# Per-sample adapter with layer norm and residual, then conditional linear with residual

A Trainium2 kernel in raw Bass, and a series of changes to it. Each change is traced through the code, then its result is given.

Each of the five engines runs its own instruction stream over 32 samples, two per loop trip, and the streams are ordered only by semaphores, whose awaited counts inside the steps come from `Step.count` and `Step.pairs`. For each sample the Tensor engine transposes `x` into `x_bank`, runs the up and down products of the adapter, transposes the normalised rows into `n_bank`, and runs the linear product into `o_bank`. Scalar and GpSimd/Vector split operands into a high and a low part so that three matmuls form each product, and GpSimd adds the identity to the diagonal blocks of `W` so that the second residual comes out of the product itself. The work is pipelined: step s handles the adapter of sample s, the turn of sample s-1 and the linear product and store of sample s-2, with many buffers doubled by sample parity. The banks `x_bank[0]` and `x_bank[1]` serve twice per sample, first for the transposes of `x` and then as `down_bank[1]` and `down_bank[2]`.

## The reference

~~~python
import numpy as np
import jax
import jax.numpy as jnp
def _softmax(x, axis=-1):
    return jax.nn.softmax(x, axis=axis)
def _gelu(x):
    return jax.nn.gelu(x, approximate=True)
def _silu(x):
    return jax.nn.silu(x)
def _sigmoid(x):
    return jax.nn.sigmoid(x)
def _layernorm(x, axis=-1, eps=1e-05):
    m = jnp.mean(x, axis=axis, keepdims=True)
    v = jnp.var(x, axis=axis, keepdims=True)
    return (x - m) / jnp.sqrt(v + eps)
def _scatter_add(tgt, idx, src, axis=0):
    return tgt.at[idx].add(src)
def _segment_sum(src, seg, n):
    return jax.ops.segment_sum(src, seg, n)
kernel_name = 'mk_cond_resid_d2_seqx_r2_25264b'
def setup_inputs(seed: int=0):
    np.random.seed(seed)
    _w = jnp.asarray
    def _rec_inputs():
        import jax
        import jax.numpy as jnp
        _rk = jax.random.key(seed)
        x = -7.109e-05 + 0.9999 * jax.random.normal(jax.random.fold_in(_rk, 1), (32, 512, 512), jnp.float32)
        _lenS = 512 - jax.random.randint(jax.random.fold_in(_rk, 7), (32,), 0, max(1, 512 // 4) + 1, jnp.int32)
        _lenS2 = 512 - jax.random.randint(jax.random.fold_in(_rk, 8), (32,), 0, max(1, 512 // 4) + 1, jnp.int32)
        itok_B_0_8 = jax.random.randint(jax.random.fold_in(_rk, 11), (32,), 0, 9, jnp.int32)
        itok_B_0_30 = jax.random.randint(jax.random.fold_in(_rk, 12), (32,), 0, 31, jnp.int32)
        return (x, itok_B_0_8, itok_B_0_30)
    x, itok_B_0_8, itok_B_0_30 = _rec_inputs()
    def _L0_cond_setup():
        import jax, jax.numpy as jnp
        import numpy as np
        LN_EPS = 1e-05
        key = jax.random.key(seed)
        ks = jax.random.split(key, 8)
        B, S, H, A, L = (32, 1024, 512, 128, 10)
        return {'hidden_states': jax.random.normal(ks[0], (B, S, H), dtype=jnp.float32), 'language_ids': jax.random.randint(ks[1], (B,), 0, L, dtype=jnp.int64), 'W1': jax.random.normal(ks[2], (L, H, A), dtype=jnp.float32) * (1.0 / np.sqrt(H)), 'b1': jnp.zeros((L, A), dtype=jnp.float32), 'W2': jax.random.normal(ks[3], (L, A, H), dtype=jnp.float32) * (1.0 / np.sqrt(A)), 'b2': jnp.zeros((L, H), dtype=jnp.float32), 'gamma': jnp.ones((L, H), dtype=jnp.float32), 'beta': jnp.zeros((L, H), dtype=jnp.float32)}
    _L0_cond_all = _L0_cond_setup()
    _L0_cond_in = {k: v for k, v in _L0_cond_all.items() if k in ('W1', 'b1', 'W2', 'b2', 'gamma', 'beta')}
    del _L0_cond_all
    def _L1_cond_setup():
        import jax, jax.numpy as jnp
        import numpy as np
        C, I, O = (32, 512, 512)
        B, T = (64, 256)
        key = jax.random.key(seed)
        kx, kc, kw, kb = jax.random.split(key, 4)
        x = jax.random.normal(kx, (B, T, I), dtype=jnp.float32)
        cat_ids = jax.random.randint(kc, (B,), 0, C)
        W = 0.02 * jax.random.normal(kw, (C, I, O), dtype=jnp.float32)
        b = jnp.zeros((C, O), dtype=jnp.float32)
        return {'x': x, 'cat_ids': cat_ids, 'W': W, 'b': b}
    _L1_cond_all = _L1_cond_setup()
    _L1_cond_in = {k: v for k, v in _L1_cond_all.items() if k in ('W', 'b')}
    del _L1_cond_all
    return {'x': x, 'itok_B_0_8': itok_B_0_8, 'itok_B_0_30': itok_B_0_30, 'L0_cond_W1': _L0_cond_in['W1'], 'L0_cond_b1': _L0_cond_in['b1'], 'L0_cond_W2': _L0_cond_in['W2'], 'L0_cond_b2': _L0_cond_in['b2'], 'L0_cond_gamma': _L0_cond_in['gamma'], 'L0_cond_beta': _L0_cond_in['beta'], 'L1_cond_W': _L1_cond_in['W'], 'L1_cond_b': _L1_cond_in['b']}
def reference(x, itok_B_0_8, itok_B_0_30, L0_cond_W1, L0_cond_b1, L0_cond_W2, L0_cond_b2, L0_cond_gamma, L0_cond_beta, L1_cond_W, L1_cond_b):
    import jax
    import jax.numpy as jnp
    def _L0_cond_ref(hidden_states, language_ids, W1, b1, W2, b2, gamma, beta):
        import jax, jax.numpy as jnp
        import numpy as np
        LN_EPS = 1e-05
        w1 = W1[language_ids]
        w2 = W2[language_ids]
        h = jnp.einsum('bsh,bha->bsa', hidden_states, w1) + b1[language_ids][:, None, :]
        h = jax.nn.relu(h)
        adapted = jnp.einsum('bsa,bah->bsh', h, w2) + b2[language_ids][:, None, :]
        x = hidden_states + adapted
        mean = jnp.mean(x, axis=-1, keepdims=True)
        var = jnp.mean(jnp.square(x - mean), axis=-1, keepdims=True)
        normed = (x - mean) * jax.lax.rsqrt(var + LN_EPS)
        return normed * gamma[language_ids][:, None, :] + beta[language_ids][:, None, :]
    def _L1_cond_ref(x, cat_ids, W, b):
        import jax, jax.numpy as jnp
        import numpy as np
        C, I, O = (32, 512, 512)
        B, T = (64, 256)
        selected_W = W[cat_ids]
        selected_b = b[cat_ids]
        if x.ndim == 2:
            return jnp.einsum('bi,bio->bo', x, selected_W) + selected_b
        return jnp.einsum('bti,bio->bto', x, selected_W) + selected_b[:, None, :]
    x = x + _L0_cond_ref(x, itok_B_0_8, L0_cond_W1, L0_cond_b1, L0_cond_W2, L0_cond_b2, L0_cond_gamma, L0_cond_beta)
    x = x + _L1_cond_ref(x, itok_B_0_30, L1_cond_W, L1_cond_b)
    return x
_drawn_inputs = setup_inputs
def setup_inputs(seed=0):
    import zlib
    import numpy as np
    out = dict(_drawn_inputs(seed))
    spreads = {'L0_cond_b1': (0.0, 0.1),
     'L0_cond_b2': (0.0, 0.1),
     'L0_cond_gamma': (1.0, 0.2),
     'L0_cond_beta': (0.0, 0.1),
     'L1_cond_b': (0.0, 0.1)}
    factors = {}
    for name, (base, spread) in spreads.items():
        noise = np.random.default_rng([zlib.crc32(name.encode()), seed]).standard_normal(out[name].shape)
        drawn = base * np.exp(spread * noise) if base else spread * noise
        out[name] = jnp.asarray(drawn.astype(out[name].dtype))
    for name, factor in factors.items():
        out[name] = (out[name] * factor).astype(out[name].dtype)
    return out
~~~

## The kernel

This version passes the check below.

~~~python
import concourse.bass as bass
from concourse import mybir
from contextlib import ExitStack
class Step:
    def __init__(self, h, p):
        self.h, self.p = h, p
    def sample(self, back):
        return 2 * self.h + (self.p - back)
    def pairs(self, back):
        return self.h + (self.p - back) // 2
    def count(self, per, back, more):
        return (2 * per) * self.h + (per * (self.p - back) + more)
    def since(self, k):
        return 2 * self.h + self.p >= k if isinstance(self.h, int) else k <= 2
def adapter_then_conditional_linear(nc, x, lang_ids, cat_ids, W1, b1, W2, b2, gamma, beta, W, b, out):
    F32 = mybir.dt.float32
    F32R = mybir.dt.float32r
    I32 = mybir.dt.int32
    ALU = mybir.AluOpType
    ACT = mybir.ActivationFunctionType
    S, T, H = x.shape
    L, _, A = W1.shape
    G = W.shape[0]
    P = 128
    NT = T // P
    NC = H // P
    NP = 2 * NC + 1
    EPS = 1e-5
    assert A == P and NT == 4 and NC == 4 and S % 2 == 0
    x_rows = x.rearrange("s (p t) h -> s p t h", t=NT)
    out_rows = out.rearrange("s (p t) h -> s p t h", t=NT)
    w1_rows = W1.rearrange("l (c p) a -> l p c a", p=P)
    w_rows = W.rearrange("g (c p) o -> g p c o", p=P)
    ctx = ExitStack()
    with ctx:
        def sb(name, shape, dt=F32):
            return ctx.enter_context(nc.sbuf_tensor(name, shape, dt))
        def bank(name):
            return ctx.enter_context(nc.psum_tensor(name, [P, 512], F32))
        def sem(name):
            return ctx.enter_context(nc.semaphore(name))
        x_tok = [sb(f"x_tok{i}", [P, NT, H]) for i in range(2)]
        w1_raw = [sb(f"w1_raw{i}", [P, NC, A]) for i in range(2)]
        w2_raw = [sb(f"w2_raw{i}", [P, H]) for i in range(2)]
        w_raw = [sb(f"w_raw{i}", [P, NC, H]) for i in range(2)]
        b2_bc = [sb(f"b2_bc{i}", [P, H]) for i in range(2)]
        b_bc = [sb(f"b_bc{i}", [P, H]) for i in range(2)]
        params = [sb(f"params{i}", [P, NP]) for i in range(2)]
        xT_hi = sb("xT_hi", [P, NC, T], F32R)
        xT_lo = sb("xT_lo", [P, NC, T], F32R)
        xT_beta = [sb(f"xT_beta{i}", [P, NC, T]) for i in range(2)]
        w1_hi = [sb(f"w1_hi{i}", [P, NC, A], F32R) for i in range(2)]
        w1_lo = [sb(f"w1_lo{i}", [P, NC, A], F32R) for i in range(2)]
        w2_hi = [sb(f"w2_hi{i}", [P, H], F32R) for i in range(2)]
        w2_lo = [sb(f"w2_lo{i}", [P, H], F32R) for i in range(2)]
        hT_hi = sb("hT_hi", [P, T], F32R)
        hT_lo = sb("hT_lo", [P, T], F32R)
        y = sb("y", [P, NT, H])
        y_sum = sb("y_sum", [P, NT])
        neg_mean = sb("neg_mean", [P, NT])
        sq_sum = sb("sq_sum", [P, NT])
        std = sb("std", [P, NT])
        r0 = sb("r0", [P, NT])
        var_eps = sb("var_eps", [P, NT])
        newton = sb("newton", [P, NT])
        newton2 = sb("newton2", [P, NT])
        rstd = sb("rstd", [P, NT])
        neg_mean_rstd = sb("neg_mean_rstd", [P, NT])
        norm = sb("norm", [P, NT, H])
        x1T_hi = [sb(f"x1T_hi{i}", [P, NC, T], F32R) for i in range(2)]
        x1T_lo = [sb(f"x1T_lo{i}", [P, NC, T], F32R) for i in range(2)]
        w_hi = [sb(f"w_hi{i}", [P, NC, H], F32R) for i in range(2)]
        w_lo = [sb(f"w_lo{i}", [P, NC, H], F32R) for i in range(2)]
        out_half = [sb(f"out_half{i}", [P, NT // 2, H]) for i in range(2)]
        ident = sb("ident", [P, P])
        eps = sb("eps", [P, 1])
        spare = sb("spare", [P, 3])
        ids = sb("ids", [1, 2, S], I32)
        param_rows = sb("param_rows", [L * NP, P])
        param_table = sb("param_table", [P, L, NP])
        x_bank = [bank(f"x_bank{i}") for i in range(2)]
        n_bank = [bank(f"n_bank{i}") for i in range(2)]
        d_bank = [bank(f"d_bank{i}") for i in range(2)]
        down_bank = [d_bank[1], x_bank[0], x_bank[1], d_bank[0]]
        o_bank = [bank(f"o_bank{i}") for i in range(2)]
        setup_in = sem("setup_in")
        x_in = [sem(f"x_in{i}") for i in range(2)]
        adapter_in = [sem(f"adapter_in{i}") for i in range(2)]
        params_in = [sem(f"params_in{i}") for i in range(2)]
        w_in = [sem(f"w_in{i}") for i in range(2)]
        b_in = [sem(f"b_in{i}") for i in range(2)]
        stored = [sem(f"stored{i}") for i in range(2)]
        table_turned = sem("table_turned")
        xT_done = sem("xT_done")
        up_done = sem("up_done")
        down_done = sem("down_done")
        nT_done = sem("nT_done")
        linear_done = sem("linear_done")
        w12_hi_done = sem("w12_hi_done")
        xT_copied = sem("xT_copied")
        norm_act_done = sem("norm_act_done")
        x1_hi_done = sem("x1_hi_done")
        w_hi_done = sem("w_hi_done")
        relu_done = sem("relu_done")
        h_hi_done = sem("h_hi_done")
        sq_done = sem("sq_done")
        std_done = sem("std_done")
        table_done = sem("table_done")
        xT_lo_done = sem("xT_lo_done")
        norm_dve_done = sem("norm_dve_done")
        x1_done = sem("x1_done")
        x1_lo_done = sem("x1_lo_done")
        h_lo_done = sem("h_lo_done")
        y_done = sem("y_done")
        mean_done = sem("mean_done")
        stat_done = sem("stat_done")
        rstd_only_done = sem("rstd_only_done")
        rstd_done = sem("rstd_done")
        out_done = sem("out_done")
        ident_done = sem("ident_done")
        w12_lo_done = sem("w12_lo_done")
        diag_done = sem("diag_done")
        x_b2_done = sem("x_b2_done")
        w_lo_done = sem("w_lo_done")
        OUT_CREDIT = 2
        STORE_CREDIT = 16
        block = ctx.enter_context(nc.Block())
        @block.sync
        def _(sp):
            sp.dma_start(ids[0:1, 0, :], lang_ids.rearrange("(o s) -> o s", o=1)).then_inc(setup_in, 16)
            sp.dma_start(ids[0:1, 1, :], cat_ids.rearrange("(o s) -> o s", o=1)).then_inc(setup_in, 16)
            def sample_id(which, s, count):
                return sp.value_load(ids[0:1, which, bass.ds(s, 1)], min_val=0, max_val=count - 1)
            def load_x(s, p):
                sp.dma_start(x_tok[p][:, :, :], x_rows[bass.ds(s, 1)].rearrange("o p t h -> p (o t) h")
                             ).then_inc(x_in[p], 16)
            def load_adapter(lang, p):
                sp.dma_start(w1_raw[p][:, :, :], w1_rows[bass.ds(lang, 1)].rearrange("o p c a -> p (o c) a")
                             ).then_inc(adapter_in[p], 16)
                sp.dma_start(w2_raw[p][:, :], W2[bass.ds(lang, 1)].rearrange("o a h -> (o a) h")
                             ).then_inc(adapter_in[p], 16)
                sp.dma_start(b2_bc[p][:, :], b2[bass.ds(lang, 1)].to_broadcast([P, H])
                             ).then_inc(adapter_in[p], 16)
            def load_params(lang, p):
                sp.dma_start(params[p][:, :], param_table[:, bass.ds(lang, 1), :].rearrange("p o n -> p (o n)")
                             ).then_inc(params_in[p], 16)
            def load_w(g, p):
                sp.dma_start(w_raw[p][:, :, :], w_rows[bass.ds(g, 1)].rearrange("o p c h -> p (o c) h")
                             ).then_inc(w_in[p], 16)
            def load_b(g, p):
                sp.dma_start(b_bc[p][:, :], b[bass.ds(g, 1)].to_broadcast([P, H])).then_inc(b_in[p], 16)
            def store(k, back, half):
                sp.wait_ge(out_done, k.count(NT, back, 2 * half + 2 + OUT_CREDIT))
                dst = out_rows[bass.ds(k.sample(back), 1)].rearrange("o p t h -> p (o t) h")
                sp.dma_start(dst[:, 2 * half:2 * half + 2, :], out_half[half][:, :, :]
                             ).then_inc(stored[half], 16)
            def step(h, p, loads=True, w_load=True, turn=True, linear=True):
                k, q = Step(h, p), 1 - p
                if w_load:
                    cat_w = sample_id(1, k.sample(0), G)
                if turn:
                    cat_b = sample_id(1, k.sample(1), G)
                if loads:
                    lang = sample_id(0, k.sample(-1), L)
                    if k.since(1):
                        sp.wait_ge(y_done, k.count(NT, 0, 0))
                    load_x(k.sample(-1), q)
                    load_adapter(lang, q)
                if turn:
                    if k.since(2):
                        sp.wait_ge(out_done, k.count(NT, 2, OUT_CREDIT))
                    load_b(cat_b, q)
                if linear:
                    store(k, 2, 0)
                if loads:
                    if k.since(1):
                        sp.wait_ge(x1_done, k.count(NC, 0, 0))
                    load_params(lang, q)
                if w_load:
                    if k.since(2):
                        sp.wait_ge(w_lo_done, k.count(1, 1, 0))
                    load_w(cat_w, p)
                if linear:
                    store(k, 2, 1)
            sp.wait_ge(setup_in, 32)
            lang0 = sample_id(0, 0, L)
            load_x(0, 0)
            load_adapter(lang0, 0)
            for rows, at in ((gamma, 0), (beta, L * NC)):
                sp.dma_start(param_rows[at:at + L * NC, :], rows.rearrange("l (c p) -> (l c) p", p=P)
                             ).then_inc(setup_in, 16)
            sp.dma_start(param_rows[2 * L * NC:L * NP, :], b1).then_inc(setup_in, 16)
            sp.wait_ge(table_done, 3)
            load_params(lang0, 0)
            step(0, 0, turn=False, linear=False)
            step(0, 1, linear=False)
            with sp.Fori(1, S // 2 - 1) as h:
                step(h, 0)
                step(h, 1)
            step(S // 2 - 1, 0)
            step(S // 2 - 1, 1, loads=False)
            for p in range(2):
                step(S // 2, p, loads=False, w_load=False, turn=p == 0)
            for half in range(2):
                sp.wait_ge(stored[half], 16 * S + STORE_CREDIT)
        @block.gpsimd
        def _(pool):
            pool.memset(ident[:, :], 0.0).then_inc(ident_done, 1)
            pool.memset(eps[:, :], EPS).then_inc(ident_done, 1)
            pool.wait_ge(ident_done, 2)
            pool.affine_select(out=ident[:, :], in_=ident[:, :], compare_op=ALU.not_equal, fill=1.0,
                               base=0, pattern=[[-1, P]], channel_multiplier=1).then_inc(ident_done, 1)
            def split_w12(k, back, p):
                pool.wait_ge(w12_hi_done, k.count(2, back, 1))
                pool.tensor_tensor(w1_lo[p][:, :, :], w1_raw[p][:, :, :], w1_hi[p][:, :, :].bitcast(F32),
                                   ALU.subtract).then_inc(w12_lo_done, 1)
                pool.wait_ge(w12_hi_done, k.count(2, back, 2))
                pool.tensor_tensor(w2_lo[p][:, :], w2_raw[p][:, :], w2_hi[p][:, :].bitcast(F32),
                                   ALU.subtract).then_inc(w12_lo_done, 1)
            def step(h, p, adapter=True, turn=True, follow=True):
                k, q = Step(h, p), 1 - p
                if turn:
                    pool.wait_ge(w_in[q], 16 * k.pairs(1) + 16)
                    raw = w_raw[q][:, :, :]
                    blocks = bass.AP(raw.tensor, raw.offset, [[NC * H, P], [H + P, NC], [1, P]])
                    pool.tensor_tensor(blocks, blocks,
                                       ident[:, :].rearrange("p (o n) -> p o n", o=1).to_broadcast([P, NC, P]),
                                       ALU.add).then_inc(diag_done, 1)
                if adapter:
                    pool.wait_ge(xT_done, k.count(NC, 0, NC))
                    for t in range(NT):
                        pool.tensor_tensor(x_tok[p][:, t, :], x_tok[p][:, t, :], b2_bc[p][:, :],
                                           ALU.add).then_inc(x_b2_done, 1)
                if turn:
                    for c in range(NC):
                        pool.wait_ge(w_hi_done, k.count(NC, 1, c + 1))
                        ins = pool.tensor_tensor(w_lo[q][:, c, :], w_raw[q][:, c, :],
                                                 w_hi[q][:, c, :].bitcast(F32), ALU.subtract)
                    ins.then_inc(w_lo_done, 1)
                if follow:
                    split_w12(k, -1, q)
            pool.wait_ge(ident_done, 3)
            split_w12(Step(0, 0), 0, 0)
            step(0, 0, turn=False)
            step(0, 1)
            with pool.Fori(1, S // 2 - 1) as h:
                step(h, 0)
                step(h, 1)
            step(S // 2 - 1, 0)
            step(S // 2 - 1, 1, follow=False)
            step(S // 2, 0, adapter=False, follow=False)
        @block.scalar
        def _(act):
            def split_w12(k, back, p):
                act.wait_ge(adapter_in[p], 48 * k.pairs(back) + 48)
                if k.since(2 + back):
                    act.wait_ge(down_done, k.count(NT, back + 1, 0))
                act.activation(w1_hi[p][:, :, :], w1_raw[p][:, :, :], ACT.Copy).then_inc(w12_hi_done, 1)
                act.activation(w2_hi[p][:, :], w2_raw[p][:, :], ACT.Copy).then_inc(w12_hi_done, 1)
            def step(h, p, adapter=True, turn=True, follow=True):
                k, q = Step(h, p), 1 - p
                def copy_xT(c):
                    act.wait_ge(xT_done, k.count(NC, 0, c + 1))
                    act.activation(xT_hi[:, c, :], x_bank[c % 2][:, :], ACT.Copy)
                    if c == 0:
                        act.wait_ge(params_in[p], 16 * k.pairs(0) + 16)
                    if c == 0 and k.since(2):
                        act.wait_ge(x1_done, k.count(NC, 1, 0))
                    act.activation(xT_beta[p][:, c, :], x_bank[c % 2][:, :], ACT.Identity,
                                   bias=params[p][:, NC + c:NC + c + 1]).then_inc(xT_copied, 1)
                def normalise(t):
                    act.activation(norm[:, t, :], y[:, t, :], ACT.Identity, scale=rstd[:, t:t + 1],
                                   bias=neg_mean_rstd[:, t:t + 1]).then_inc(norm_act_done, 1)
                def x1_hi(c):
                    act.wait_ge(x1_done, k.count(NC, 1, c + 1))
                    act.activation(x1T_hi[q][:, c, :], n_bank[c % 2][:, :], ACT.Copy).then_inc(x1_hi_done, 1)
                if adapter:
                    copy_xT(0)
                    copy_xT(1)
                if turn:
                    act.wait_ge(rstd_done, k.count(1, 0, 0))
                    if k.since(2):
                        act.wait_ge(nT_done, k.count(NC, 1, 0))
                    normalise(0)
                    normalise(1)
                if adapter:
                    copy_xT(2)
                    copy_xT(3)
                if turn:
                    x1_hi(0)
                    x1_hi(1)
                    act.wait_ge(diag_done, k.count(1, 0, 0))
                    for c in range(NC):
                        act.activation(w_hi[q][:, c, :], w_raw[q][:, c, :], ACT.Copy).then_inc(w_hi_done, 1)
                if adapter:
                    act.wait_ge(up_done, k.count(1, 0, 1))
                    act.activation(d_bank[0][:, :], d_bank[0][:, :], ACT.Relu,
                                   bias=params[p][:, 2 * NC:NP]).then_inc(relu_done, 1)
                    act.wait_ge(relu_done, k.count(1, 0, 1))
                    act.activation(hT_hi[:, :], d_bank[0][:, :], ACT.Copy).then_inc(h_hi_done, 1)
                if turn:
                    x1_hi(2)
                    x1_hi(3)
                if follow:
                    split_w12(k, -1, q)
                if adapter:
                    for t in range(NT):
                        act.wait_ge(y_done, k.count(NT, 0, t + 1))
                        if t % 2 == 0:
                            act.wait_ge(mean_done, k.count(2, 0, t // 2 + 1))
                        act.activation(norm[:, t, :], y[:, t, :], ACT.Square, bias=neg_mean[:, t:t + 1],
                                       accum_out=sq_sum[:, t:t + 1]).then_inc(sq_done, 1)
                    act.wait_ge(sq_done, k.count(NT, 0, NT))
                    act.activation(std[:, :], sq_sum[:, :], ACT.Sqrt, scale=1.0 / H,
                                   bias=eps[:, 0:1]).then_inc(std_done, 1)
            act.wait_ge(ident_done, 3)
            split_w12(Step(0, 0), 0, 0)
            step(0, 0, turn=False)
            step(0, 1)
            with act.Fori(1, S // 2 - 1) as h:
                step(h, 0)
                step(h, 1)
            step(S // 2 - 1, 0)
            step(S // 2 - 1, 1, follow=False)
            step(S // 2, 0, adapter=False, follow=False)
        @block.vector
        def _(dve):
            STATS = 4
            dve.memset(spare[:, 0:1], 0.0).then_inc(out_done, OUT_CREDIT)
            for half in range(2):
                dve.memset(spare[:, 1 + half:2 + half], 0.0).then_inc(stored[half], STORE_CREDIT)
            dve.wait_ge(table_turned, 1)
            turned = n_bank[0]
            for at, n, lo in ((0, NC, 0), (L * NC, NC, NC), (2 * L * NC, 1, 2 * NC)):
                dve.tensor_copy(param_table[:, :, lo:lo + n],
                                turned[:, at:at + L * n].rearrange("p (l n) -> p l n", n=n)
                                ).then_inc(table_done, 1)
            def step(h, p, adapter=True, turn=True, linear=True):
                k, q = Step(h, p), 1 - p
                def xT_low(c):
                    dve.wait_ge(xT_copied, k.count(NC, 0, c + 1))
                    dve.tensor_tensor(xT_lo[:, c, :], x_bank[c % 2][:, :], xT_hi[:, c, :].bitcast(F32),
                                      ALU.subtract).then_inc(xT_lo_done, 1)
                def normalise(t):
                    dve.tensor_scalar(norm[:, t, :], y[:, t, :], rstd[:, t:t + 1], neg_mean_rstd[:, t:t + 1],
                                      ALU.mult, ALU.add).then_inc(norm_dve_done, 1)
                def output(t):
                    dve.wait_ge(linear_done, k.count(NT, 2, t + 1))
                    if t == 0:
                        dve.wait_ge(b_in[p], 16 * k.pairs(2) + 16)
                    if t % 2 == 0:
                        dve.wait_ge(stored[t // 2], k.count(16, 2, STORE_CREDIT))
                    dve.tensor_tensor(out_half[t // 2][:, t % 2, :], o_bank[t % 2][:, :], b_bc[p][:, :],
                                      ALU.add).then_inc(out_done, 1)
                def x1(c):
                    dve.wait_ge(nT_done, k.count(NC, 1, c + 1))
                    dve.scalar_tensor_tensor(n_bank[c % 2][:, :], n_bank[c % 2][:, :], params[q][:, c:c + 1],
                                             xT_beta[q][:, c, :], ALU.mult, ALU.add).then_inc(x1_done, 1)
                def x1_low(c):
                    dve.wait_ge(x1_hi_done, k.count(NC, 1, c + 1))
                    dve.tensor_tensor(x1T_lo[q][:, c, :], n_bank[c % 2][:, :], x1T_hi[q][:, c, :].bitcast(F32),
                                      ALU.subtract).then_inc(x1_lo_done, 1)
                def y_tile(t):
                    dve.wait_ge(down_done, k.count(NT, 0, t + 1))
                    dve.wait_ge(x_b2_done, k.count(NT, 0, t + 1))
                    dve.scalar_tensor_tensor(y[:, t, :], down_bank[t][:, :], 1.0, x_tok[p][:, t, :],
                                             ALU.mult, ALU.add, accum_out=y_sum[:, t:t + 1]
                                             ).then_inc(y_done, 1)
                def mean(i):
                    dve.wait_ge(y_done, k.count(NT, 0, 2 * i + 2))
                    dve.tensor_scalar(neg_mean[:, 2 * i:2 * i + 2], y_sum[:, 2 * i:2 * i + 2], -1.0 / H, None,
                                      ALU.mult).then_inc(mean_done, 1)
                if turn:
                    normalise(2)
                    normalise(3)
                if adapter:
                    xT_low(0)
                    xT_low(1)
                if linear:
                    output(0)
                if adapter:
                    xT_low(2)
                    xT_low(3)
                if turn:
                    x1(0)
                    x1(1)
                    x1_low(0)
                    x1_low(1)
                if linear:
                    output(1)
                if turn:
                    x1(2)
                if adapter:
                    dve.wait_ge(h_hi_done, k.count(1, 0, 1))
                    dve.tensor_tensor(hT_lo[:, :], d_bank[0][:, :], hT_hi[:, :].bitcast(F32),
                                      ALU.subtract).then_inc(h_lo_done, 1)
                if turn:
                    x1(3)
                    x1_low(2)
                if adapter:
                    if k.since(1):
                        dve.wait_ge(norm_act_done, k.count(2, 0, 0))
                    y_tile(0)
                    y_tile(1)
                    mean(0)
                    y_tile(2)
                    y_tile(3)
                    mean(1)
                if turn:
                    x1_low(3)
                if linear:
                    output(2)
                if adapter:
                    dve.wait_ge(sq_done, k.count(NT, 0, NT))
                    dve.tensor_scalar(var_eps[:, :], sq_sum[:, :], 1.0 / H, EPS, ALU.mult, ALU.add
                                      ).then_inc(stat_done, 1)
                if linear:
                    output(3)
                if adapter:
                    dve.wait_ge(std_done, k.count(1, 0, 1))
                    dve.reciprocal(r0[:, :], std[:, :]).then_inc(stat_done, 1)
                    dve.wait_ge(stat_done, k.count(STATS, 0, 2))
                    dve.scalar_tensor_tensor(newton[:, :], r0[:, :], -0.5, var_eps[:, :], ALU.mult, ALU.mult
                                             ).then_inc(stat_done, 1)
                    dve.wait_ge(stat_done, k.count(STATS, 0, 3))
                    dve.tensor_tensor(newton2[:, :], newton[:, :], r0[:, :], ALU.mult).then_inc(stat_done, 1)
                    dve.wait_ge(stat_done, k.count(STATS, 0, 4))
                    dve.scalar_tensor_tensor(rstd[:, :], newton2[:, :], 1.5, r0[:, :], ALU.add, ALU.mult
                                             ).then_inc(rstd_only_done, 1)
                    dve.wait_ge(rstd_only_done, k.count(1, 0, 1))
                    dve.tensor_tensor(neg_mean_rstd[:, :], neg_mean[:, :], rstd[:, :], ALU.mult
                                      ).then_inc(rstd_done, 1)
                    dve.wait_ge(rstd_done, k.count(1, 0, 1))
            step(0, 0, turn=False, linear=False)
            step(0, 1, linear=False)
            with dve.Fori(1, S // 2) as h:
                step(h, 0)
                step(h, 1)
            step(S // 2, 0, adapter=False)
            step(S // 2, 1, adapter=False, turn=False)
        @block.tensor
        def _(pe):
            def split_product(acc, lhs_hi, lhs_lo, rhs_hi, rhs_lo, first, last):
                pe.matmul(acc, lhs_hi, rhs_hi, start=first, stop=False)
                pe.matmul(acc, lhs_hi, rhs_lo, start=False, stop=False)
                return pe.matmul(acc, lhs_lo, rhs_hi, start=False, stop=last)
            def step(h, p, adapter=True, turn=True, linear=True):
                k, q = Step(h, p), 1 - p
                first = not k.since(1)
                def turn_x(c):
                    if c == 0:
                        pe.wait_ge(x_in[p], 16 * k.pairs(0) + 16)
                    if c >= 2:
                        pe.wait_ge(xT_lo_done, k.count(NC, 0, c - 1))
                    elif not first:
                        pe.wait_ge(y_done, k.count(NT, 1, c + 2))
                    for t in range(NT):
                        ins = pe.transpose(x_bank[c % 2][:, t * P:(t + 1) * P],
                                           x_tok[p][:, t, c * P:(c + 1) * P], ident[:, :])
                    ins.then_inc(xT_done, 1)
                def turn_norm(c):
                    if c == 0:
                        pe.wait_ge(norm_act_done, k.count(2, 0, 0))
                        pe.wait_ge(norm_dve_done, k.count(2, 0, 0))
                    if k.since(2) or c >= 2:
                        pe.wait_ge(x1_lo_done, k.count(NC, 1, c - 1))
                    for t in range(NT):
                        ins = pe.transpose(n_bank[c % 2][:, t * P:(t + 1) * P],
                                           norm[:, t, c * P:(c + 1) * P], ident[:, :])
                    ins.then_inc(nT_done, 1)
                def up():
                    pe.wait_ge(xT_lo_done, k.count(NC, 0, NC))
                    pe.wait_ge(w12_lo_done, k.count(2, 0, 1))
                    if not first:
                        pe.wait_ge(y_done, k.count(NT, 0, 0))
                    for c in range(NC):
                        ins = split_product(d_bank[0][:, :], w1_hi[p][:, c, :], w1_lo[p][:, c, :],
                                            xT_hi[:, c, :], xT_lo[:, c, :], c == 0, c == NC - 1)
                    ins.then_inc(up_done, 1)
                def down(t):
                    if t == 0:
                        pe.wait_ge(h_lo_done, k.count(1, 0, 1))
                        pe.wait_ge(w12_lo_done, k.count(2, 0, 2))
                    tokens = slice(t * P, (t + 1) * P)
                    split_product(down_bank[t][:, :], hT_hi[:, tokens], hT_lo[:, tokens],
                                  w2_hi[p][:, :], w2_lo[p][:, :], True, True).then_inc(down_done, 1)
                def linear_tile(t):
                    if t == 0:
                        pe.wait_ge(x1_lo_done, k.count(NC, 2, NC))
                        pe.wait_ge(w_lo_done, k.count(1, 1, 0))
                    pe.wait_ge(out_done, k.count(NT, 2, t - 1 + OUT_CREDIT))
                    tokens = slice(t * P, (t + 1) * P)
                    for c in range(NC):
                        ins = split_product(o_bank[t % 2][:, :], x1T_hi[p][:, c, tokens], x1T_lo[p][:, c, tokens],
                                            w_hi[p][:, c, :], w_lo[p][:, c, :], c == 0, c == NC - 1)
                    ins.then_inc(linear_done, 1)
                if adapter:
                    turn_x(0)
                    turn_x(1)
                if linear:
                    linear_tile(0)
                if adapter:
                    turn_x(2)
                    turn_x(3)
                if turn:
                    turn_norm(0)
                    turn_norm(1)
                if linear:
                    linear_tile(1)
                if adapter:
                    up()
                if turn:
                    turn_norm(2)
                    turn_norm(3)
                if linear:
                    linear_tile(2)
                if adapter:
                    for t in range(NT):
                        down(t)
                if linear:
                    linear_tile(3)
            pe.wait_ge(ident_done, 3)
            pe.wait_ge(setup_in, 80)
            pe.transpose(n_bank[0][:, 0:L * NP], param_rows[:, :], ident[0:L * NP, 0:L * NP]
                         ).then_inc(table_turned, 1)
            pe.wait_ge(table_done, 3)
            step(0, 0, turn=False, linear=False)
            step(0, 1, linear=False)
            with pe.Fori(1, S // 2) as h:
                step(h, 0)
                step(h, 1)
            step(S // 2, 0, adapter=False)
            step(S // 2, 1, adapter=False, turn=False)
_INS = ["x", "itok_B_0_8", "itok_B_0_30", "L0_cond_W1", "L0_cond_b1", "L0_cond_W2", "L0_cond_b2",
        "L0_cond_gamma", "L0_cond_beta", "L1_cond_W", "L1_cond_b"]
def kernel(**inputs):
    import numpy as _np
    import concourse.bacc as _bacc
    from concourse import mybir as _mybir
    from concourse.bass_utils import run_bass_kernel_spmd as _run
    nc = _bacc.Bacc("TRN2", target_bir_lowering=False, num_devices=1)
    arrays, args = {}, []
    for name in _INS:
        a = _np.ascontiguousarray(inputs[name])
        arrays[f"in_{name}"] = a
        args.append(nc.dram_tensor(f"in_{name}", a.shape, _mybir.dt.from_np(a.dtype), kind="ExternalInput").ap())
    shape = inputs["x"].shape
    args.append(nc.dram_tensor("out", shape, _mybir.dt.float32, kind="ExternalOutput").ap())
    adapter_then_conditional_linear(nc, *args)
    r = _run(nc, [arrays], core_ids=[0])
    return r.results[0]["out"]
~~~

## The check

Each version is built for the chip and then run in the instruction-level simulator with its race detector on. The run must end, and the outputs must be finite and agree with the reference within bounds. A version can fail by a data race (a PSUM bank conflict among them), a semaphore race, a deadlock, NaN or inf, wrong values, a read of memory that it has not written, or a refusal by the build. The simulator fills memory that was never written with NaN and refuses most reads of bytes that still belong to an earlier tile.

## Change 1, to the kernel above

~~~diff
--- before.py
+++ after.py
@@ -74,7 +74,7 @@
         out_half = [sb(f"out_half{i}", [P, NT // 2, H]) for i in range(2)]
         ident = sb("ident", [P, P])
         eps = sb("eps", [P, 1])
-        spare = sb("spare", [P, 3])
+        spare = sb("spare", [P, 4])
         ids = sb("ids", [1, 2, S], I32)
         param_rows = sb("param_rows", [L * NP, P])
         param_table = sb("param_table", [P, L, NP])
@@ -83,7 +83,8 @@
         d_bank = [bank(f"d_bank{i}") for i in range(2)]
         down_bank = [d_bank[1], x_bank[0], x_bank[1], d_bank[0]]
         o_bank = [bank(f"o_bank{i}") for i in range(2)]
-        setup_in = sem("setup_in")
+        ids_in = sem("ids_in")
+        rows_in = sem("rows_in")
         x_in = [sem(f"x_in{i}") for i in range(2)]
         adapter_in = [sem(f"adapter_in{i}") for i in range(2)]
         params_in = [sem(f"params_in{i}") for i in range(2)]
@@ -127,8 +128,8 @@
         block = ctx.enter_context(nc.Block())
         @block.sync
         def _(sp):
-            sp.dma_start(ids[0:1, 0, :], lang_ids.rearrange("(o s) -> o s", o=1)).then_inc(setup_in, 16)
-            sp.dma_start(ids[0:1, 1, :], cat_ids.rearrange("(o s) -> o s", o=1)).then_inc(setup_in, 16)
+            sp.dma_start(ids[0:1, 0, :], lang_ids.rearrange("(o s) -> o s", o=1)).then_inc(ids_in, 16)
+            sp.dma_start(ids[0:1, 1, :], cat_ids.rearrange("(o s) -> o s", o=1)).then_inc(ids_in, 16)
             def sample_id(which, s, count):
                 return sp.value_load(ids[0:1, which, bass.ds(s, 1)], min_val=0, max_val=count - 1)
             def load_x(s, p):
@@ -182,14 +183,10 @@
                     load_w(cat_w, p)
                 if linear:
                     store(k, 2, 1)
-            sp.wait_ge(setup_in, 32)
+            load_x(0, 0)
+            sp.wait_ge(ids_in, 32)
             lang0 = sample_id(0, 0, L)
-            load_x(0, 0)
             load_adapter(lang0, 0)
-            for rows, at in ((gamma, 0), (beta, L * NC)):
-                sp.dma_start(param_rows[at:at + L * NC, :], rows.rearrange("l (c p) -> (l c) p", p=P)
-                             ).then_inc(setup_in, 16)
-            sp.dma_start(param_rows[2 * L * NC:L * NP, :], b1).then_inc(setup_in, 16)
             sp.wait_ge(table_done, 3)
             load_params(lang0, 0)
             step(0, 0, turn=False, linear=False)
@@ -257,7 +254,7 @@
                     act.wait_ge(down_done, k.count(NT, back + 1, 0))
                 act.activation(w1_hi[p][:, :, :], w1_raw[p][:, :, :], ACT.Copy).then_inc(w12_hi_done, 1)
                 act.activation(w2_hi[p][:, :], w2_raw[p][:, :], ACT.Copy).then_inc(w12_hi_done, 1)
-            def step(h, p, adapter=True, turn=True, follow=True):
+            def step(h, p, adapter=True, turn=True, follow=True, split_first=False):
                 k, q = Step(h, p), 1 - p
                 def copy_xT(c):
                     act.wait_ge(xT_done, k.count(NC, 0, c + 1))
@@ -286,6 +283,8 @@
                 if adapter:
                     copy_xT(2)
                     copy_xT(3)
+                if split_first:
+                    split_w12(k, 0, p)
                 if turn:
                     x1_hi(0)
                     x1_hi(1)
@@ -313,9 +312,13 @@
                     act.wait_ge(sq_done, k.count(NT, 0, NT))
                     act.activation(std[:, :], sq_sum[:, :], ACT.Sqrt, scale=1.0 / H,
                                    bias=eps[:, 0:1]).then_inc(std_done, 1)
-            act.wait_ge(ident_done, 3)
-            split_w12(Step(0, 0), 0, 0)
-            step(0, 0, turn=False)
+            for rows, at in ((gamma, 0), (beta, L * NC)):
+                act.dma_start(param_rows[at:at + L * NC, :], rows.rearrange("l (c p) -> (l c) p", p=P)
+                              ).then_inc(rows_in, 16)
+            act.dma_start(param_rows[2 * L * NC:L * NP, :], b1).then_inc(rows_in, 16)
+            act.wait_ge(ident_done, 2)
+            act.activation(spare[:, 3:4], eps[:, :], ACT.Sqrt)
+            step(0, 0, turn=False, split_first=True)
             step(0, 1)
             with act.Fori(1, S // 2 - 1) as h:
                 step(h, 0)
@@ -414,9 +417,6 @@
                     dve.wait_ge(sq_done, k.count(NT, 0, NT))
                     dve.tensor_scalar(var_eps[:, :], sq_sum[:, :], 1.0 / H, EPS, ALU.mult, ALU.add
                                       ).then_inc(stat_done, 1)
-                if linear:
-                    output(3)
-                if adapter:
                     dve.wait_ge(std_done, k.count(1, 0, 1))
                     dve.reciprocal(r0[:, :], std[:, :]).then_inc(stat_done, 1)
                     dve.wait_ge(stat_done, k.count(STATS, 0, 2))
@@ -431,6 +431,8 @@
                     dve.tensor_tensor(neg_mean_rstd[:, :], neg_mean[:, :], rstd[:, :], ALU.mult
                                       ).then_inc(rstd_done, 1)
                     dve.wait_ge(rstd_done, k.count(1, 0, 1))
+                if linear:
+                    output(3)
             step(0, 0, turn=False, linear=False)
             step(0, 1, linear=False)
             with dve.Fori(1, S // 2) as h:
@@ -450,10 +452,8 @@
                 def turn_x(c):
                     if c == 0:
                         pe.wait_ge(x_in[p], 16 * k.pairs(0) + 16)
-                    if c >= 2:
+                    if not first or c >= 2:
                         pe.wait_ge(xT_lo_done, k.count(NC, 0, c - 1))
-                    elif not first:
-                        pe.wait_ge(y_done, k.count(NT, 1, c + 2))
                     for t in range(NT):
                         ins = pe.transpose(x_bank[c % 2][:, t * P:(t + 1) * P],
                                            x_tok[p][:, t, c * P:(c + 1) * P], ident[:, :])
@@ -520,7 +520,7 @@
                 if linear:
                     linear_tile(3)
             pe.wait_ge(ident_done, 3)
-            pe.wait_ge(setup_in, 80)
+            pe.wait_ge(rows_in, 48)
             pe.transpose(n_bank[0][:, 0:L * NP], param_rows[:, :], ident[0:L * NP, 0:L * NP]
                          ).then_inc(table_turned, 1)
             pe.wait_ge(table_done, 3)
~~~

The change splits `setup_in` into `ids_in` and `rows_in`, reorders the start-up work, moves `output(3)` behind the `rstd` chain, and makes `turn_x` wait on `xT_lo_done` where it waited on `y_done`. Two things are to be checked: whether `y_tile` has read `x_bank[0]` and `x_bank[1]` before the next sample's `turn_x` overwrites them, and whether `output(3)` in its later position leaves every wait satisfiable.

`down_bank = [d_bank[1], x_bank[0], x_bank[1], d_bank[0]]`, so `down(1)` and `down(2)` write the two `x_bank`s, and `y_tile(1)` and `y_tile(2)` read them. Sample 1's `turn_x(0)` awaits `xT_lo_done` at `k.count(NC, 0, c - 1)`, which is 4 + 0 - 1 = 3. Sample 0's `up()` has already waited for 4. The other wait, `x_in[1]` at 16, is met by a load that SP issues in `step(0, 0)` without any `y_done` wait.

With `linear=False`, the Tensor engine goes from `down(3)` straight to `turn_x(0)` and transposes into `x_bank[0]`. Vector's `y_tile(1)` is held only until `down_done` and `x_b2_done` reach 2, so nothing orders its read against that write. `turn_x(1)`, awaiting 4, exposes `x_bank[1]` likewise.

`output(3)` awaits `linear_done` at 4(s-2)+4, raised by `linear_tile(3)`, which needs `out_done` at 4(s-2)+4. With `OUT_CREDIT` of 2, that is `output(1)`. The `std_done` chain needs `sq_done`, fed by `y_done` and `mean_done`, so these waits can be met. The collision on `x_bank[0]` remains.

Verdict: it fails with a data race.

Result: the version failed with a data race.

~~~text
PsumBankConflict: PSUM bank conflict (core 0): DVE READ(x_bank0) and the earlier PE WRITE(x_bank0) both use PSUM bank 0, partitions 0-31, and nothing orders them: the earlier instruction is PE instruction #45 and engine DVE is only synchronized with PE instructions through #35. Two engines may not access one 2048-byte PSUM bank within the same 32-partition quadrant at the same time, reads included and whether or not their bytes overlap (here partitions 0-127 on PE and 0-127 on DVE): the bank is one single-ported RAM per partition and the hardware does not arbitrate. On trn2 the NEFF runs to completion and NRT reports TRAINIUM_NC_ERROR_TYPE_PSUM_COLLISION (NRT_EXEC_COMPLETED_WITH_ERR, code 1004), a colliding read can return corrupted data and a colliding Activation or DVE write is mostly dropped; measured for every pairing of a PE write, an Activation read or write and a DVE read or write in one block, clean across quadrants and across banks. Order the two with a semaphore wait, or put them on different banks. (neuron-cc's scheduler fences such pairs, in a pass concourse does not run; Tile serializes the accesses to each PSUM bank.)
[cut]
~~~

## Change 2, to the kernel above

~~~diff
--- before.py
+++ after.py
@@ -74,7 +74,7 @@
         out_half = [sb(f"out_half{i}", [P, NT // 2, H]) for i in range(2)]
         ident = sb("ident", [P, P])
         eps = sb("eps", [P, 1])
-        spare = sb("spare", [P, 3])
+        spare = sb("spare", [P, 4])
         ids = sb("ids", [1, 2, S], I32)
         param_rows = sb("param_rows", [L * NP, P])
         param_table = sb("param_table", [P, L, NP])
@@ -83,7 +83,8 @@
         d_bank = [bank(f"d_bank{i}") for i in range(2)]
         down_bank = [d_bank[1], x_bank[0], x_bank[1], d_bank[0]]
         o_bank = [bank(f"o_bank{i}") for i in range(2)]
-        setup_in = sem("setup_in")
+        ids_in = sem("ids_in")
+        rows_in = sem("rows_in")
         x_in = [sem(f"x_in{i}") for i in range(2)]
         adapter_in = [sem(f"adapter_in{i}") for i in range(2)]
         params_in = [sem(f"params_in{i}") for i in range(2)]
@@ -127,8 +128,8 @@
         block = ctx.enter_context(nc.Block())
         @block.sync
         def _(sp):
-            sp.dma_start(ids[0:1, 0, :], lang_ids.rearrange("(o s) -> o s", o=1)).then_inc(setup_in, 16)
-            sp.dma_start(ids[0:1, 1, :], cat_ids.rearrange("(o s) -> o s", o=1)).then_inc(setup_in, 16)
+            sp.dma_start(ids[0:1, 0, :], lang_ids.rearrange("(o s) -> o s", o=1)).then_inc(ids_in, 16)
+            sp.dma_start(ids[0:1, 1, :], cat_ids.rearrange("(o s) -> o s", o=1)).then_inc(ids_in, 16)
             def sample_id(which, s, count):
                 return sp.value_load(ids[0:1, which, bass.ds(s, 1)], min_val=0, max_val=count - 1)
             def load_x(s, p):
@@ -182,14 +183,10 @@
                     load_w(cat_w, p)
                 if linear:
                     store(k, 2, 1)
-            sp.wait_ge(setup_in, 32)
+            load_x(0, 0)
+            sp.wait_ge(ids_in, 32)
             lang0 = sample_id(0, 0, L)
-            load_x(0, 0)
             load_adapter(lang0, 0)
-            for rows, at in ((gamma, 0), (beta, L * NC)):
-                sp.dma_start(param_rows[at:at + L * NC, :], rows.rearrange("l (c p) -> (l c) p", p=P)
-                             ).then_inc(setup_in, 16)
-            sp.dma_start(param_rows[2 * L * NC:L * NP, :], b1).then_inc(setup_in, 16)
             sp.wait_ge(table_done, 3)
             load_params(lang0, 0)
             step(0, 0, turn=False, linear=False)
@@ -257,7 +254,7 @@
                     act.wait_ge(down_done, k.count(NT, back + 1, 0))
                 act.activation(w1_hi[p][:, :, :], w1_raw[p][:, :, :], ACT.Copy).then_inc(w12_hi_done, 1)
                 act.activation(w2_hi[p][:, :], w2_raw[p][:, :], ACT.Copy).then_inc(w12_hi_done, 1)
-            def step(h, p, adapter=True, turn=True, follow=True):
+            def step(h, p, adapter=True, turn=True, follow=True, split_first=False):
                 k, q = Step(h, p), 1 - p
                 def copy_xT(c):
                     act.wait_ge(xT_done, k.count(NC, 0, c + 1))
@@ -286,6 +283,8 @@
                 if adapter:
                     copy_xT(2)
                     copy_xT(3)
+                if split_first:
+                    split_w12(k, 0, p)
                 if turn:
                     x1_hi(0)
                     x1_hi(1)
@@ -313,9 +312,13 @@
                     act.wait_ge(sq_done, k.count(NT, 0, NT))
                     act.activation(std[:, :], sq_sum[:, :], ACT.Sqrt, scale=1.0 / H,
                                    bias=eps[:, 0:1]).then_inc(std_done, 1)
-            act.wait_ge(ident_done, 3)
-            split_w12(Step(0, 0), 0, 0)
-            step(0, 0, turn=False)
+            for rows, at in ((gamma, 0), (beta, L * NC)):
+                act.dma_start(param_rows[at:at + L * NC, :], rows.rearrange("l (c p) -> (l c) p", p=P)
+                              ).then_inc(rows_in, 16)
+            act.dma_start(param_rows[2 * L * NC:L * NP, :], b1).then_inc(rows_in, 16)
+            act.wait_ge(ident_done, 2)
+            act.activation(spare[:, 3:4], eps[:, :], ACT.Sqrt)
+            step(0, 0, turn=False, split_first=True)
             step(0, 1)
             with act.Fori(1, S // 2 - 1) as h:
                 step(h, 0)
@@ -520,7 +523,7 @@
                 if linear:
                     linear_tile(3)
             pe.wait_ge(ident_done, 3)
-            pe.wait_ge(setup_in, 80)
+            pe.wait_ge(rows_in, 48)
             pe.transpose(n_bank[0][:, 0:L * NP], param_rows[:, :], ident[0:L * NP, 0:L * NP]
                          ).then_inc(table_turned, 1)
             pe.wait_ge(table_done, 3)
~~~

The change splits `setup_in` into `ids_in` and `rows_in`, loads `param_rows` from the Scalar queue, adds an early `Sqrt` into `spare`, and moves the first `split_w12` behind `copy_xT(3)`. Two things are to be checked: whether `ident_done` at 2 guarantees that `eps` is written before the `Sqrt` reads it, and whether the first sample's waits on `w12_hi_done` and `params_in` form no cycle.

GpSimd's two memsets, of `ident` and of `eps`, each add 1 to `ident_done`. The third increment belongs to `affine_select`, which is issued only after `pool.wait_ge(ident_done, 2)`. A count of 2 therefore needs both memsets, and `eps` is written when the early `Sqrt` reads it. The `Sqrt` writes `spare[:, 3:4]`, while Vector's memsets use columns 0 to 2.

Scalar issues the three `param_rows` loads before any wait, so `rows_in` reaches 48. The table transpose follows, then `table_done` at 3, then `load_params(lang0, 0)`, which brings `params_in[0]` to 16. `copy_xT(0)` to `copy_xT(3)` need that, `turn_x` and Vector's `xT_low`; none of these awaits `w12_lo_done`.

Scalar's `split_w12(k, 0, p)` then awaits `adapter_in[0]` at 48, from three loads that SP issues before its `table_done` wait, and `k.since(2)` is false. It raises `w12_hi_done` to 2, GpSimd raises `w12_lo_done` to 2, and `up()`, which awaits 1 of it, then releases the Relu. The chain runs one way.

Verdict: it passes the check.

Result: the version passed the check.

## Change 3, on top of change 2

~~~diff
--- before.py
+++ after.py
@@ -366,19 +366,19 @@
                 def y_tile(t):
                     dve.wait_ge(down_done, k.count(NT, 0, t + 1))
                     dve.wait_ge(x_b2_done, k.count(NT, 0, t + 1))
-                    dve.scalar_tensor_tensor(y[:, t, :], down_bank[t][:, :], 1.0, x_tok[p][:, t, :],
+                    dve.scalar_tensor_tensor(y[:, t, :], d_bank[(t + 1) % 2][:, :], 1.0, x_tok[p][:, t, :],
                                              ALU.mult, ALU.add, accum_out=y_sum[:, t:t + 1]
                                              ).then_inc(y_done, 1)
                 def mean(i):
                     dve.wait_ge(y_done, k.count(NT, 0, 2 * i + 2))
                     dve.tensor_scalar(neg_mean[:, 2 * i:2 * i + 2], y_sum[:, 2 * i:2 * i + 2], -1.0 / H, None,
                                       ALU.mult).then_inc(mean_done, 1)
+                if adapter:
+                    xT_low(0)
+                    xT_low(1)
                 if turn:
                     normalise(2)
                     normalise(3)
-                if adapter:
-                    xT_low(0)
-                    xT_low(1)
                 if linear:
                     output(0)
                 if adapter:
~~~

The change makes `y_tile` read `d_bank[(t + 1) % 2]` in place of `down_bank[t]`, and puts `xT_low(0)` and `xT_low(1)` ahead of `normalise(2)` and `normalise(3)`. Two things are to be checked: whether `xT_copied` can reach the counts `xT_low` awaits without needing `norm_dve_done` from the same step, and whether each `y_tile(t)` reads the bank that `down(t)` writes.

`xT_low(0)` and `xT_low(1)` await `xT_copied` at 4s+1 and 4s+2, raised by `copy_xT(0)` and `copy_xT(1)`, which open Scalar's step. Those follow `turn_x(0)` and `turn_x(1)`, the first work of the Tensor engine's step. `norm_dve_done` is awaited only in `turn_norm(0)`, which comes later. The swapped order closes no circle.

`down(t)` writes `down_bank[t]`, that is `d_bank[1]`, `x_bank[0]`, `x_bank[1]`, `d_bank[0]` for t = 0 to 3. `y_tile(t)` reads `d_bank[(t + 1) % 2]`, that is `d_bank[1]`, `d_bank[0]`, `d_bank[1]`, `d_bank[0]`. Tiles 1 and 2 differ.

In sample 0, `y_tile(1)` starts once `down_done` and `x_b2_done` reach 2. The Tensor engine meanwhile continues through `down(2)` into `down(3)`, which awaits nothing and writes `d_bank[0]`. A `down_done` of 2 does not cover that write, so Vector can read a bank being written. A second fault is that `y_tile(2)` takes `d_bank[1]`, holding the product of `down(0)`; Vector issues `y_tile(1)` earlier, so the collision on `d_bank[0]` is met first.

Verdict: it fails with a data race.

Result: the version failed with a data race.

~~~text
PsumBankConflict: PSUM bank conflict (core 0): DVE READ(d_bank0) and the earlier PE WRITE(d_bank0) both use PSUM bank 4, partitions 0-31, and nothing orders them: the earlier instruction is PE instruction #41 and engine DVE is only synchronized with PE instructions through #35. Two engines may not access one 2048-byte PSUM bank within the same 32-partition quadrant at the same time, reads included and whether or not their bytes overlap (here partitions 0-127 on PE and 0-127 on DVE): the bank is one single-ported RAM per partition and the hardware does not arbitrate. On trn2 the NEFF runs to completion and NRT reports TRAINIUM_NC_ERROR_TYPE_PSUM_COLLISION (NRT_EXEC_COMPLETED_WITH_ERR, code 1004), a colliding read can return corrupted data and a colliding Activation or DVE write is mostly dropped; measured for every pairing of a PE write, an Activation read or write and a DVE read or write in one block, clean across quadrants and across banks. Order the two with a semaphore wait, or put them on different banks. (neuron-cc's scheduler fences such pairs, in a pass concourse does not run; Tile serializes the accesses to each PSUM bank.)
[cut]
~~~

## Change 4, on top of change 2

~~~diff
--- before.py
+++ after.py
@@ -400,6 +400,9 @@
                 if turn:
                     x1(3)
                     x1_low(2)
+                    x1_low(3)
+                if linear:
+                    output(2)
                 if adapter:
                     if k.since(1):
                         dve.wait_ge(norm_act_done, k.count(2, 0, 0))
@@ -409,11 +412,6 @@
                     y_tile(2)
                     y_tile(3)
                     mean(1)
-                if turn:
-                    x1_low(3)
-                if linear:
-                    output(2)
-                if adapter:
                     dve.wait_ge(sq_done, k.count(NT, 0, NT))
                     dve.tensor_scalar(var_eps[:, :], sq_sum[:, :], 1.0 / H, EPS, ALU.mult, ALU.add
                                       ).then_inc(stat_done, 1)
~~~

The change moves `x1_low(3)` and `output(2)` on the Vector engine ahead of the `y_tile` and `mean` calls. Two things are to be checked: whether `linear_done` and `stored[1]` can reach the counts `output(2)` awaits without any `y_tile` of the same step, and whether `x1_hi(3)` can raise `x1_hi_done` for `x1_low(3)` before that step's `y_done` advances.

In step s, `output(2)` awaits `linear_done` at 4(s-2)+3, from `linear_tile(2)`, which the Tensor engine issues after `turn_norm(3)` and ahead of every `down(t)`. That tile awaits `out_done` at 4(s-2)+3. Less the credit of 2, this is `output(0)`, already behind on Vector. `up()`, earlier still, awaits `y_done` at 4s, which is the previous sample's total.

`stored[1]` is awaited at 16(s-2)+16, of which 16 is `STORE_CREDIT`, so s-2 stores must have landed. The last of these is issued in SP's step s-1 and needs `output(3)` of Vector's step s-1. No `y_tile` of step s is involved in either count.

`x1_low(3)` awaits `x1_hi_done` at 4(s-1)+4. Scalar's `x1_hi(3)` needs `x1(3)`, which Vector issues just ahead of `x1_low(2)`. In Scalar's step, `x1_hi(3)` stands after the `hT_hi` copy and before the Square loop, where `y_done` is first awaited. Both moved calls can complete, and the order of the increments on `x1_lo_done` and `out_done` is unchanged.

Verdict: it passes the check.

Result: the version passed the check.

## Change 5, to the kernel above

~~~diff
--- before.py
+++ after.py
@@ -262,8 +262,6 @@
                 def copy_xT(c):
                     act.wait_ge(xT_done, k.count(NC, 0, c + 1))
                     act.activation(xT_hi[:, c, :], x_bank[c % 2][:, :], ACT.Copy)
-                    if c == 0:
-                        act.wait_ge(params_in[p], 16 * k.pairs(0) + 16)
                     if c == 0 and k.since(2):
                         act.wait_ge(x1_done, k.count(NC, 1, 0))
                     act.activation(xT_beta[p][:, c, :], x_bank[c % 2][:, :], ACT.Identity,
@@ -301,8 +299,6 @@
                 if turn:
                     x1_hi(2)
                     x1_hi(3)
-                if follow:
-                    split_w12(k, -1, q)
                 if adapter:
                     for t in range(NT):
                         act.wait_ge(y_done, k.count(NT, 0, t + 1))
~~~

The change removes the wait on `params_in[p]` from `copy_xT` and the `split_w12(k, -1, q)` call from the Scalar engine's `step`. Two things are to be checked: whether the reads of `params[p]` as a bias are still ordered after the `load_params` transfer that fills it, and whether `w12_hi_done` still reaches every count that GpSimd's `split_w12` awaits after the first sample.

`load_params(lang0, 0)` fills `params[0]` by a transfer on SP's queue, issued after `table_done` reaches 3, and signals `params_in[0]`. Scalar's `copy_xT(0)` of sample 0 now awaits only `xT_done` at 1, since `k.since(2)` is false. It then reads `params[p][:, NC + c:NC + c + 1]` as the bias for `xT_beta[0]`.

`xT_done` comes from `turn_x(0)`, which needs `table_done` and `x_in[0]`. Both can stand while the `params[0]` transfer is in flight. The Trainium skill's page "DMA: Bandwidth & Descriptors" states that only the full 16 on a transfer's semaphore shows that its data has landed. Scalar has awaited none of it, so the read races with the transfer.

On Scalar only `split_w12(Step(0, 0), 0, 0)` remains, leaving `w12_hi_done` at 2. GpSimd's call at the end of `step(0, 0)` awaits `k.count(2, -1, 1)` = 3, which never comes. `w12_lo_done` stays at 2, and sample 1's `up()` awaits 3, a deadlock. Sample 0's `copy_xT(0)` precedes that stall, so the race on `params[0]` is met first.

Verdict: it fails with a data race.

Result: the version failed with a data race.

~~~text
RaceCondition: Single-core race (core 0)
READ(params0) without proper synchronization with prior op WRITE(params0) that updates params_in0 to 16, but this READ only waited on params_in0 >= 0. The prior op is SDMA packets on HWDGE queue of SP (qSPDynamicHW) engines 0,1,2,3,4,5,6,7,8,9,10,11,12,13,14,15 (#9 on engine 0).
Prior Instruction I-86 :  SP DMACopy out=[dt.float32@params0_set:[[9, 128], [1, 9]]] in=[dt.float32@param_table_set:R[SP_tmp_84][[90, 128], [1, 9]]] queue=qSPDynamicHW mode=Copy oob_is_err=True cce_op=AluOpType.bypass single_packet=False ant_dge_precooked=False  update:S[params_in0]+=16
[cut]
~~~
